# A change to a kernel

A Trainium2 kernel in raw Bass. Each change is traced through the code before it is run; then its result is given, and at the end why.

## The inputs

The reference program's inputs, by name, type and shape:

~~~text
dense_ctx: float32 [1024, 16]
ids: int32 [1024, 32]
tbl_0: float32 [12500, 16]
tbl_1: float32 [125000, 16]
tbl_2: float32 [12500, 16]
tbl_3: float32 [12500, 16]
tbl_4: float32 [1000, 16]
tbl_5: float32 [1250, 16]
tbl_6: float32 [1250, 16]
tbl_7: float32 [1250, 16]
tbl_8: float32 [125000, 16]
tbl_9: float32 [1250, 16]
tbl_10: float32 [1250, 16]
tbl_11: float32 [1250, 16]
tbl_12: float32 [1000, 16]
tbl_13: float32 [1000, 16]
tbl_14: float32 [12500, 16]
tbl_15: float32 [1000, 16]
tbl_16: float32 [1000, 16]
tbl_17: float32 [125000, 16]
tbl_18: float32 [1000, 16]
tbl_19: float32 [1000, 16]
tbl_20: float32 [12500, 16]
tbl_21: float32 [12500, 16]
tbl_22: float32 [1250, 16]
tbl_23: float32 [1250, 16]
tbl_24: float32 [1000, 16]
tbl_25: float32 [12500, 16]
tbl_26: float32 [125000, 16]
tbl_27: float32 [12500, 16]
tbl_28: float32 [12500, 16]
tbl_29: float32 [1000, 16]
tbl_30: float32 [1000, 16]
tbl_31: float32 [125000, 16]
W_top1: float32 [208, 512]
b_top1: float32 [512]
W_top2: float32 [512, 256]
b_top2: float32 [256]
W_top3: float32 [256, 1]
L0_rec_W0: float32 [32, 32, 64]
L0_rec_W1: float32 [32, 64, 64]
L0_rec_W2: float32 [32, 64, 64]
~~~

## The kernel

This version passes the check below.

~~~python
from contextlib import ExitStack
import concourse.bass as bass
from concourse import mybir
F32 = mybir.dt.float32
I32 = mybir.dt.int32
ALU = mybir.AluOpType
ACT = mybir.ActivationFunctionType
AX_X = mybir.AxisListType.X
P = 128
BATCH = 1024
FIELDS = 32
DIM = 16
HK = 64
LAYERS = 3
THREADS = 2
ROWS = 32
COLS = ROWS * DIM
UNITS = BATCH // (THREADS * ROWS)
TILES = BATCH // P
STEPS = FIELDS // 2
B_GATHER = P // FIELDS
GATHERS = ROWS // B_GATHER
Q = P // FIELDS
Q_APART = STEPS // 2
KEPT = 2 * FIELDS + Q_APART
BLOCK = 4
BLOCKS = STEPS // BLOCK
FIRST_STEP = {1: 0, 2: 2 * BLOCK}
DOUBLES = STEPS // 2
AHEAD = 2
SUM_TILES = 4
L0_STEPS = SUM_TILES + 1
PARTNER, PARTNER_APART = 4, 12
BY_PRODUCTS = frozenset((0, j) for j in range(4, 16, 2))
DVE_RING = 10
WARM_UP = 16
UNIT_SLOTS = 2 * STEPS + L0_STEPS
DELTA = 20
L2_SLOT = STEPS + L0_STEPS
LEAD = 5
SPLIT_BEGIN, SPLIT_PACE, SPLIT_L2 = DELTA - 15.5, 0.66, DELTA - 4
H1, H2 = 512, 256
REST = HK + DIM
MLP_CHUNKS = ((0, 512), (512, 384), (896, 128))
MLP_PARTS = [(layer, j) for layer, width in ((1, H1), (2, H2)) for j in range(width // HK)] + [(3, 0)]
MLP_STEPS = {1: 2, 2: H1 // P, 3: H2 // P}
MLP_LOADS = 16 * 6
def begin(c, j):
    return DELTA * c + UNIT_SLOTS * j
def split(c, j, layer):
    return (c, j) == (0, 0) and layer < 2
def sum_slot(c, j):
    if j < 0:
        return (-6, SPLIT_BEGIN + 7.5)[c]
    if j == 0:
        return begin(c, 0) + (20, 10)[c]
    return begin(c, j) + ((10, 6)[c] if j == 1 else 4)
def l0_slot(c, j):
    if j < 0:
        return (-L0_STEPS, SPLIT_L2 - 1.1)[c]
    return begin(c, j) + (26 if (c, j) == (0, 0) else STEPS)
def evac0_slot(c, j):
    if j < 0:
        return (-0.2, begin(1, 0) - 0.2)[c]
    return begin(c, j) + (32 if (c, j) == (0, 0) else 29)
def step_slot(c, j, layer, i):
    at = begin(c, j)
    if split(c, j, layer):
        return at + SPLIT_BEGIN + SPLIT_PACE * i
    if (c, j, layer) == (0, 0, 2):
        return at + SPLIT_L2 + i + (L0_STEPS if i >= 10 else 0)
    return at + (layer - 1) * L2_SLOT + i
def pool_doubles(c, j, layer):
    if j == 0 and layer == 1:
        return ()
    if j + AHEAD >= UNITS:
        return {1: (3, 6), 2: (3, 7)}[layer]
    return {1: (6,), 2: ((3, 7), (3, 7) if (0, j) in BY_PRODUCTS else (5,))[c]}[layer]
def by_pool(c, j, layer, i):
    return i // 2 in pool_doubles(c, j, layer)
def dve_positions(c, j, layer):
    return [i for i in range(STEPS) if not by_pool(c, j, layer, i)]
def dve_before(c, j, layer, i=0):
    whole = sum(len(dve_positions(c, n, l)) for n in range(j) for l in (1, 2))
    if layer == 2:
        whole += len(dve_positions(c, j, 1))
    return whole + sum(n < i for n in dve_positions(c, j, layer))
def pool_before(c, j, layer, i=0):
    whole = sum(len(pool_doubles(c, n, l)) for n in range(j) for l in (1, 2))
    if layer == 2:
        whole += len(pool_doubles(c, j, 1))
    return whole + sum(2 * d < i for d in pool_doubles(c, j, layer))
def dve_groups(c, j, layer):
    return [(i, 2) for i in range(0, STEPS, 2) if not by_pool(c, j, layer, i)]
def pairs_slot(c, j):
    return begin(c, j) + 6
def squares_before(c, j):
    return sum(1 if (d, n) in BY_PRODUCTS else 3 for n in range(j + 1) for d in range(THREADS) if (n, d) < (j, c))
def sums_before(c, j):
    return sum(4 * ((d, n) not in BY_PRODUCTS) for n in range(j + 1) for d in range(THREADS) if (n, d) < (j, c))
def products_before(c, j):
    return sum((c, n) in BY_PRODUCTS for n in range(j))
def squares_of_sums(c, j):
    return 0 if (c, j) in BY_PRODUCTS else squares_before(c, j) + 1
def mlp_plan():
    first = [begin(c, UNITS - 1) + STEPS for c in range(THREADS)]
    last = [begin(c, UNITS) for c in range(THREADS)]
    layer1, layer2 = range(H1 // HK), range(H1 // HK, (H1 + H2) // HK)
    end = len(MLP_PARTS) - 1
    runs = [(0, first[0], [(0, i) for i in layer1[0:2]]),
            (1, first[1], [(0, i) for i in layer1[2:4]]),
            (0, last[0], [(0, i) for i in layer1[4:8]] + [(0, i) for i in layer2[0:2]]),
            (1, last[1], [(0, layer2[3])] + [(1, i) for i in layer1[1::2]] + [(2, i) for i in layer1[1::2]]
             + [(1, i) for i in layer2[1::2]] + [(0, end)] + [(2, i) for i in layer2[1::2]]),
            (0, last[1], [(0, layer2[2])] + [(1, i) for i in layer1[0::2]] + [(2, i) for i in layer1[0::2]]
             + [(1, i) for i in layer2[0::2]] + [(2, i) for i in layer2[0::2]] + [(1, end), (2, end)])]
    plan, until = [], {}
    for half, at, parts in runs:
        for n, i in parts:
            steps = MLP_STEPS[MLP_PARTS[i][0]]
            one = MLP_CHUNKS[n][1] / COLS
            if i == end:
                at = max([at] + [until[n, before] for before in layer2 if (n, before) in until])
            plan.append((at, one, half, n, i))
            at += steps * one
            until[n, i] = at
    return sorted(plan)
def mlp_done_order():
    ends = [(at + one * (MLP_STEPS[MLP_PARTS[i][0]] - 1), n, i, half) for at, one, half, n, i in mlp_plan()]
    return [(end + 1.2, n, i, half) for end, n, i, half in sorted(ends, key=lambda part: part[0])]
def in_order(works):
    return [work[1:] for work in sorted(works, key=lambda work: work[0])]
def units():
    return [(c, j) for j in range(UNITS) for c in range(THREADS)]
def pe_order():
    works = []
    for c, j in [(c, -1) for c in range(THREADS)] + units():
        at = begin(c, j)
        if j >= 0:
            works += [(step_slot(c, j, layer, i), "step", c, j, layer, i) for layer in (1, 2) for i in range(STEPS)]
        if j + 1 < UNITS:
            if (c, j + 1) not in BY_PRODUCTS:
                works.append((sum_slot(c, j) + 0.5, "sums", c, j + 1, 0, 0))
            works += [(l0_slot(c, j) + i, "layer0", c, j + 1, 0, i) for i in range(L0_STEPS)]
    for number, (at, one, half, n, i) in enumerate(mlp_plan()):
        works += [(at + one * k, "mlp", number, half, n, i, k) for k in range(MLP_STEPS[MLP_PARTS[i][0]])]
    return in_order(works)
def z_slot(layer, tile):
    j = 2 * tile + 1
    return {0: evac0_slot(1, j - 1) + 4, 1: begin(1, j) + STEPS + 5, 2: begin(1, j + 1) + 2}[layer]
def act_order():
    works = []
    for c, j in [(c, -1) for c in range(THREADS)] + units():
        at = begin(c, j)
        if j >= 0:
            works.append((SPLIT_L2 - 1.1 if (c, j) == (0, 0) else at + STEPS, "finish", 1, c, j))
            works.append((at + UNIT_SLOTS, "finish", 2, c, j))
        if j + 1 < UNITS:
            works.append((sum_slot(c, j) + 1.5, "squares", 0, c, j + 1))
            works.append((evac0_slot(c, j), "finish", 0, c, j + 1))
    works += [(z_slot(layer, tile) + 1, "place", layer, tile, 0) for layer in range(LAYERS) for tile in range(TILES)]
    works += [(at, "mlp", half, n, i) for at, n, i, half in mlp_done_order()]
    return in_order(works)
def dve_order():
    works = []
    for c, j in units():
        at = begin(c, j)
        works += [(step_slot(c, j, 1, i) - LEAD, "product", c, j, 1, i, width) for i, width in dve_groups(c, j, 1)]
        earliest = SPLIT_L2 - 2 if (c, j) == (0, 0) else at + STEPS + 2.5
        works += [(max(step_slot(c, j, 2, i) - LEAD, earliest + i / 100), "product", c, j, 2, i, width)
                  for i, width in dve_groups(c, j, 2)]
        if (c, j + 1) in BY_PRODUCTS:
            works.append((pairs_slot(c, j), "pairs", c, j + 1, 0, 0, 0))
    works += [(z_slot(layer, tile), "sum", layer, tile, 0, 0, 0) for layer in range(LAYERS) for tile in range(TILES)]
    return in_order(works)
def pool_order():
    works = []
    for c, j in units():
        at = begin(c, j)
        works += [(at + 2 * d - 5, "product", c, j, 1, d) for d in pool_doubles(c, j, 1)]
        works += [(max(step_slot(c, j, 2, 2 * d) - 5, SPLIT_L2 + 1 if (c, j) == (0, 0) else at + 20), "product", c, j, 2, d)
                  for d in pool_doubles(c, j, 2)]
        if j + AHEAD < UNITS:
            first, pace = ((SPLIT_L2 + 2, 1.6), (SPLIT_L2 + 14, 1.9))[c] if j == 0 else (at - 3, 3.7)
            works += [(first + pace * e, "gather", c, j + AHEAD, 0, e) for e in range(GATHERS)]
    return in_order(works)
def sp_order():
    works = []
    for c, j in units():
        at = begin(c, j)
        if j + 1 < UNITS:
            works.append((at + 22, "block", c, j + 1, 2))
            works.append((at + 26, "block", c, j + 1, 3))
        if j + 2 < UNITS:
            works.append((at + 28, "stage", c, j + 2, 0))
            works.append((at + 30, "block", c, j + 2, 0))
            if (c, j + 2) in BY_PRODUCTS:
                works.append((at + 32, "partners", c, j + 2, 0))
            works.append((at + 34, "block", c, j + 2, 1))
    works.append((begin(0, UNITS - 1) + 1, "mlp", 0, 0, 0))
    return in_order(works)
def cin_tower(nc, dense_ctx, ids, base, table, w_top1, b_top1, w_top2, b_top2, w_top3,
              w0_ab, w0_ba, w0_diag, w0_near, w0_far, in_pair, of_field, w1, w2, ident, out):
    with ExitStack() as ctx:
        def sb(name, shape, dt=F32):
            return ctx.enter_context(nc.sbuf_tensor(name, shape, dt))
        def psum(name, shape):
            return ctx.enter_context(nc.psum_tensor(name, shape, F32))
        def sem(name):
            return ctx.enter_context(nc.semaphore(name))
        def sems(name):
            return [sem(f"{name}{c}") for c in range(THREADS)]
        x0_rows = nc.dram_tensor("x0_rows", (THREADS * UNITS * KEPT, COLS), F32, kind="Internal").ap()
        x0_wide = sb("x0_wide", [P, THREADS, 6, BLOCK * COLS])
        dve_ring = sb("dve_ring", [P, THREADS, DVE_RING, COLS])
        pool_ring = sb("pool_ring", [P, THREADS, 2, COLS])
        gathered = sb("gathered", [P, THREADS, 2, GATHERS * DIM])
        pair_squares = sb("pair_squares", [P, THREADS, SUM_TILES, COLS])
        own_squares = sb("own_squares", [P, THREADS, COLS])
        x_sb = sb("x_sb", [P, 2, THREADS, COLS])
        layer_out = sb("layer_out", [P, LAYERS, 2, COLS])
        z_half = sb("z_half", [P, LAYERS, 2, ROWS])
        features = sb("features", [P, 2, BATCH])
        w0_sb = sb("w0_sb", [P, SUM_TILES, HK])
        w0d_sb = sb("w0d_sb", [P, HK])
        w0p_sb = sb("w0p_sb", [P, SUM_TILES, HK])
        w0p_diag = sb("w0p_diag", [P, HK])
        in_pair_sb = sb("in_pair_sb", [P, P])
        w_sb = [sb(f"w_sb{l}", [P, STEPS, HK]) for l in (1, 2)]
        ident_sb = sb("ident_sb", [P, P])
        idx = sb("idx", [P, THREADS * UNITS, GATHERS], I32)
        base_sb = sb("base_sb", [P, GATHERS], I32)
        acc = [psum(f"acc{i}", [P, COLS]) for i in range(2)]
        sums_ps = psum("sums_ps", [P, 2, COLS])
        x_ps = psum("x_ps", [P, 4, COLS])
        BANK = {(2, 0): 0, (1, 1): 1, (2, 1): 2, (1, 0): 3}
        w0b_sb = pool_ring[:, 0, 0, 0:SUM_TILES * HK].rearrange("p (t k) -> p t k", k=HK)
        of_field_sb = pool_ring[:, 0, 1, :].rearrange("p (t n) -> p t n", n=P)
        w0f_sb = pool_ring[:, 1, 1, 0:SUM_TILES * HK].rearrange("p (t k) -> p t k", k=HK)
        dense = pool_ring[:, 1, 0, 0:TILES * DIM].rearrange("p (t f) -> p t f", f=DIM)
        free0 = x0_wide[:, 0, 0:2, :].rearrange("p a n -> p (a n)")
        taken = [0]
        def mlp(n, rows=P):
            taken[0] += n
            return free0[0:rows, taken[0] - n:taken[0]]
        wt1 = mlp(2 * H1).rearrange("p (c j) -> p c j", c=2)
        wt2 = mlp(H1 // P * H2).rearrange("p (c j) -> p c j", j=H2)
        wt3 = mlp(H2 // P * HK).rearrange("p (c k) -> p c k", k=HK)
        b1 = mlp(H1 // HK)
        b2 = mlp(H2 // HK)
        y_sb = mlp(BATCH, 1)
        h1 = x0_wide[:, 1, 0:2, :].rearrange("p a (c n) -> p (a c) n", n=BATCH)
        h2 = pair_squares[:, 0].rearrange("p (c s) n -> p c (s n)", c=H2 // P)
        mlp_banks = [sums_ps[:, 0, :], sums_ps[:, 1, :], x_ps[:, BANK[1, 0], :], x_ps[:, BANK[2, 0], :]]
        mlp_starts = [(n, i) for _, _, _, n, i in mlp_plan()]
        mlp_ends = [(n, i) for _, n, i, _ in mlp_done_order()]
        def mlp_bank(n, i):
            return mlp_banks[mlp_starts.index((n, i)) % len(mlp_banks)]
        def mlp_count(n, i):
            return mlp_ends.index((n, i)) + 1
        weights = sem("weights")
        weights_b = sem("weights_b")
        pair_weights = sem("pair_weights")
        step_weights = sem("step_weights")
        w0_added = sem("w0_added")
        w0_halved = sem("w0_halved")
        w0_summed = sem("w0_summed")
        idx_loaded = sem("idx_loaded")
        idx_made = sem("idx_made")
        rows_gathered = [sems(f"rows_gathered{h}_") for h in range(2)]
        x0_staged = sems("x0_staged")
        near_loaded = sems("near_loaded")
        x0_loaded = [sems(f"x0_loaded{i}_") for i in range(6)]
        sums_made = sem("sums_made")
        squares_made = sem("squares_made")
        partners_loaded = sems("partners_loaded")
        partners_placed = sems("partners_placed")
        pairs_made = sems("pairs_made")
        dve_made = sems("dve_made")
        dve_used = sems("dve_used")
        pool_made = sems("pool_made")
        pool_used = sems("pool_used")
        layer0_done = sems("layer0_done")
        x_ps_made = {l: sems(f"x_ps_made{l}_") for l in (1, 2)}
        x_sb_made = {l: sems(f"x_sb_made{l}_") for l in (1, 2)}
        out_made = [sems(f"out_made{l}_") for l in range(LAYERS)]
        z_half_made = [sem(f"z_half_made{l}") for l in range(LAYERS)]
        z_made = [sem(f"z_made{l}") for l in range(LAYERS)]
        dense_loaded = sem("dense_loaded")
        mlp_loaded = sem("mlp_loaded")
        dense_turned = sem("dense_turned")
        dense_made = sem("dense_made")
        mlp_done = sem("mlp_done")
        hidden_made = sem("hidden_made")
        y_written = sem("y_written")
        def block_slot(j, block):
            return 2 * (j % 2) + block if block < 2 else 2 + block
        def block_loads(j, block):
            return 16 * (j + 1 if block >= 2 else j // 2 + 1)
        def wait_block(eng, c, j, block):
            eng.wait_ge(x0_loaded[block_slot(j, block)][c], block_loads(j, block))
        def wait_first_step(eng, c, j):
            eng.wait_ge(near_loaded[c], 16 * (j + 1))
        def wait_layer(eng, layer, c, j):
            if layer == 0:
                eng.wait_ge(layer0_done[c], j + 1)
            elif by_pool(c, j, layer, STEPS - 1):
                eng.wait_ge(pool_used[c], pool_before(c, j, layer, STEPS))
            else:
                eng.wait_ge(dve_used[c], dve_before(c, j, layer, STEPS))
        def step_at(layer, i):
            return (FIRST_STEP[layer] + i) % STEPS
        def x0_step(c, j, layer, i, width=1):
            t = step_at(layer, i)
            return x0_wide[:, c, block_slot(j, t // BLOCK), (t % BLOCK) * COLS:(t % BLOCK + width) * COLS]
        def partner_steps(c):
            return pair_squares[:, c, SUM_TILES - 1, :]
        def sum_banks(c, j):
            if (c, j) == (1, 0):
                return BANK[1, 1]
            return BANK[2, 0] if c == 0 and j != 1 else BANK[2, 1]
        def out_half(c):
            return slice(c * HK, (c + 1) * HK)
        def made_in(c, j, layer):
            if split(c, j, layer):
                first, second = slice(0, COLS // 2), slice(COLS // 2, COLS)
                return [(first, acc[0][out_half(0), first]), (second, acc[1][out_half(1), second])]
            return [(slice(0, COLS), acc[j % 2][out_half(c), :])]
        block = ctx.enter_context(nc.Block())
        @block.sync
        def _(sp):
            def rows_of(c, j):
                return x0_rows[(THREADS * j + c) * KEPT:(THREADS * j + c + 1) * KEPT, :]
            def stage(c, j):
                sp.wait_ge(rows_gathered[j % 2][c], 16 * GATHERS * (j // 2 + 1))
                rows, wide = rows_of(c, j), GATHERS * DIM
                sp.dma_start(bass.AP(rows.tensor, rows.offset, [[wide, P], [FIELDS * COLS, 2], [1, wide]]),
                             gathered[:, c, j % 2, :].unsqueeze(1).broadcast_to([P, 2, wide])).then_inc(x0_staged[c], 16)
                again = Q_APART * B_GATHER
                sp.dma_start(bass.AP(rows.tensor, rows.offset + 2 * FIELDS * COLS, [[wide, again], [1, wide]]),
                             gathered[0:again, c, j % 2, :]).then_inc(x0_staged[c], 16)
            def load_partners(c, j):
                rows = rows_of(c, j)
                sp.wait_ge(layer0_done[c], j)
                sp.dma_start(partner_steps(c),
                             bass.AP(rows.tensor, rows.offset + PARTNER * COLS,
                                     [[COLS, FIELDS], [PARTNER_APART * COLS, Q], [1, COLS]])).then_inc(partners_loaded[c], 16)
            def load_steps(c, j, t, n, done):
                rows = rows_of(c, j)
                src = bass.AP(rows.tensor, rows.offset + t * COLS,
                              [[COLS, FIELDS], [Q_APART * COLS, Q], [1, n * COLS]])
                sp.dma_start(x0_step(c, j, 1, t, n), src).then_inc(done, 16)
            def load_first_step(c, j):
                load_steps(c, j, 0, 1, near_loaded[c])
            def load_block(c, j, blk):
                first = 1 if blk == 0 else 0
                load_steps(c, j, blk * BLOCK + first, BLOCK - first, x0_loaded[block_slot(j, blk)][c])
            def block_read(c, j, blk):
                last = (BLOCK * blk - FIRST_STEP[2]) % STEPS + BLOCK
                sp.wait_ge(dve_made[c], dve_before(c, j, 2, last))
                if pool_before(c, j, 2, last):
                    sp.wait_ge(pool_made[c], pool_before(c, j, 2, last))
            sp.dma_start(idx[:], ids).then_inc(idx_loaded, 16)
            sp.dma_start(base_sb[:], base).then_inc(idx_loaded, 16)
            sp.dma_start(dense, dense_ctx.rearrange("(t p) f -> p t f", p=P)).then_inc(dense_loaded, 16)
            sp.dma_start(ident_sb[:], ident).then_inc(weights, 16)
            sp.dma_start(w0_sb[:], w0_ab).then_inc(weights_b, 16)
            sp.dma_start(w0b_sb, w0_ba).then_inc(weights_b, 16)
            sp.dma_start(of_field_sb, of_field).then_inc(weights, 16)
            sp.dma_start(w0d_sb[:], w0_diag).then_inc(weights, 16)
            sp.dma_start(in_pair_sb[:], in_pair).then_inc(weights, 16)
            sp.dma_start(w_sb[0][:], w1).then_inc(step_weights, 16)
            sp.dma_start(w_sb[1][:], w2).then_inc(step_weights, 16)
            sp.dma_start(w0p_sb[:], w0_near).then_inc(pair_weights, 16)
            sp.dma_start(w0f_sb, w0_far).then_inc(pair_weights, 16)
            sp.dma_start(w0p_diag[:], w0_diag).then_inc(pair_weights, 16)
            stage(0, 0)
            sp.wait_ge(x0_staged[0], 32)
            load_first_step(0, 0)
            load_block(0, 0, 0)
            load_block(0, 0, 1)
            load_block(0, 0, 2)
            load_block(0, 0, 3)
            stage(1, 0)
            sp.wait_ge(x0_staged[1], 32)
            load_first_step(1, 0)
            load_block(1, 0, 0)
            load_block(1, 0, 1)
            stage(0, 1)
            sp.wait_ge(x0_staged[0], 64)
            load_first_step(0, 1)
            load_block(1, 0, 2)
            load_block(1, 0, 3)
            stage(1, 1)
            sp.wait_ge(x0_staged[1], 64)
            load_first_step(1, 1)
            load_block(0, 1, 0)
            load_block(0, 1, 1)
            load_block(1, 1, 0)
            load_block(1, 1, 1)
            for work, c, j, blk in in_order_of_sp:
                if work == "stage":
                    stage(c, j)
                elif work == "partners":
                    load_partners(c, j)
                elif work == "block":
                    if blk < 2:
                        block_read(c, j - 2, blk)
                        if blk == 0:
                            sp.wait_ge(x0_staged[c], 32 * (j + 1))
                            load_first_step(c, j)
                    else:
                        block_read(c, j - 1, blk)
                    load_block(c, j, blk)
                else:
                    block_read(0, UNITS - 2, 1)
                    sp.dma_start(wt1[:, 0, :], w_top1[0:P, :]).then_inc(mlp_loaded, 16)
                    sp.dma_start(wt1[0:REST, 1, :], w_top1[P:, :]).then_inc(mlp_loaded, 16)
                    sp.dma_start(wt2, w_top2.rearrange("(c p) j -> p c j", p=P)).then_inc(mlp_loaded, 16)
                    sp.dma_start(wt3, w_top3).then_inc(mlp_loaded, 16)
                    sp.dma_start(b1, b_top1).then_inc(mlp_loaded, 16)
                    sp.dma_start(b2, b_top2).then_inc(mlp_loaded, 16)
            for n, (first, rows) in enumerate(MLP_CHUNKS):
                sp.wait_ge(hidden_made, mlp_count(n, len(MLP_PARTS) - 1))
                sp.dma_start(out[first:first + rows, :].rearrange("n a -> a n"),
                             y_sb[:, first:first + rows]).then_inc(y_written, 16)
            sp.wait_ge(y_written, 16 * len(MLP_CHUNKS))
        @block.gpsimd
        def _(pool):
            def gather(c, j, e):
                if e == 0 and j >= 2:
                    pool.wait_ge(x0_staged[c], 32 * (j - 1))
                unit = THREADS * j + c
                pool.indirect_dma_start(
                    gathered[:, c, j % 2, e * DIM:(e + 1) * DIM], None, table,
                    bass.IndirectOffsetOnAxis(ap=idx[:, unit, e:e + 1], axis=0)).then_inc(rows_gathered[j % 2][c], 16)
            def product(c, j, layer, d):
                if d == pool_doubles(c, j, layer)[0]:
                    pool.wait_ge(x_sb_made[layer][c], 2 * (j + 1))
                if layer == 1:
                    wait_block(pool, c, j, 2 * d // BLOCK)
                n = pool_before(c, j, layer, 2 * d)
                if n:
                    pool.wait_ge(pool_used[c], n)
                nc.gpsimd.tensor_tensor(
                    pool_ring[:, c], x0_step(c, j, layer, 2 * d, 2).rearrange("p (s n) -> p s n", n=COLS),
                    x_sb[:, layer - 1, c, :].unsqueeze(1).broadcast_to([P, 2, COLS]),
                    ALU.mult).then_inc(pool_made[c], 1)
            pool.wait_ge(idx_loaded, 32)
            nc.gpsimd.tensor_tensor(idx[:, 0, :], idx[:, 0, :], base_sb[:], ALU.add).then_inc(idx_made, 1)
            pool.wait_ge(idx_made, 1)
            for e in range(GATHERS):
                gather(0, 0, e)
            rest = base_sb[:].unsqueeze(1).broadcast_to([P, THREADS * UNITS - 1, GATHERS])
            nc.gpsimd.tensor_tensor(idx[:, 1:, :], idx[:, 1:, :], rest, ALU.add).then_inc(idx_made, 1)
            pool.wait_ge(idx_made, 2)
            for c, j in ((1, 0), (0, 1), (1, 1)):
                for e in range(GATHERS):
                    gather(c, j, e)
            pool.wait_ge(w0_summed, 1)
            pool.wait_ge(w0_added, 2)
            for work, c, j, layer, i in in_order_of_pool:
                if work == "gather":
                    gather(c, j, i)
                else:
                    product(c, j, layer, i)
        @block.scalar
        def _(act):
            def squares(c, j):
                if (c, j) in BY_PRODUCTS:
                    act.wait_ge(partners_loaded[c], 16 * (products_before(c, j) + 1))
                    act.wait_ge(squares_made, squares_before(c, j))
                    nc.scalar.copy(sums_ps[:, 0, :], partner_steps(c)).then_inc(partners_placed[c], 1)
                    act.wait_ge(layer0_done[c], j)
                else:
                    act.wait_ge(sums_made, sums_before(c, j) + 4)
                    bank = sum_banks(c, j)
                    nc.scalar.activation(pair_squares[:, c, 0:2, :], x_ps[:, bank:bank + 2, :],
                                         ACT.Square).then_inc(squares_made, 1)
                    nc.scalar.activation(pair_squares[:, c, 2:4, :], sums_ps[:], ACT.Square).then_inc(squares_made, 1)
                wait_first_step(act, c, j)
                nc.scalar.activation(own_squares[:, c, :], x0_step(c, j, 1, 0), ACT.Square,
                                     scale=Q ** -0.5).then_inc(squares_made, 1)
            def finish(layer, c, j):
                h, tile = j % 2, j // 2
                wait_layer(act, layer, c, j)
                if layer == 0 and c == 0 and j > 0 and squares_of_sums(1, j):
                    act.wait_ge(squares_made, squares_of_sums(1, j))
                if layer == 0 and c == 1 and 0 < j < UNITS - 1 and squares_of_sums(0, j + 1):
                    act.wait_ge(squares_made, squares_of_sums(0, j + 1))
                if layer == 1 and j < UNITS - 1 and (c, j) != (0, 0) and squares_of_sums(c, j + 1):
                    act.wait_ge(squares_made, squares_of_sums(c, j + 1))
                if layer < 2:
                    for half in range(2):
                        for cols, part in made_in(c, j, layer):
                            done = nc.scalar.activation(x_ps[out_half(half), BANK[layer + 1, c], cols], part, ACT.Relu)
                        done.then_inc(x_ps_made[layer + 1][c], 1)
                if tile > 0:
                    act.wait_ge(z_half_made[layer], tile)
                for cols, part in made_in(c, j, layer):
                    done = nc.scalar.activation(layer_out[out_half(c), layer, h, cols], part, ACT.Relu)
                done.then_inc(out_made[layer][c], 1)
                if layer < 2:
                    act.wait_ge(out_made[layer][c], j + 1)
                    for half in range(2):
                        nc.scalar.copy(x_sb[out_half(half), layer, c, :],
                                       layer_out[out_half(c), layer, h, :]).then_inc(x_sb_made[layer + 1][c], 1)
            def place(layer, tile):
                act.wait_ge(z_half_made[layer], tile + 1)
                rows = slice(HK, P) if layer == 1 else slice(0, HK)
                to = features[rows, layer // 2, tile * P:(tile + 1) * P].rearrange("k (h c r) -> k h c r", h=2, c=2)
                for c in range(THREADS):
                    nc.scalar.copy(to[:, :, c, :], z_half[out_half(c), layer, :, :]).then_inc(z_made[layer], 1)
            def hidden(half, n, i):
                (layer, j), (first, rows) = MLP_PARTS[i], MLP_CHUNKS[n]
                act.wait_ge(mlp_done, mlp_count(n, i))
                bank = mlp_bank(n, i)
                if layer == 3:
                    nc.scalar.copy(y_sb[:, first:first + rows], bank[half * HK:half * HK + 1, 0:rows]).then_inc(hidden_made, 1)
                else:
                    bias, dst = ((b1, h1), (b2, h2))[layer - 1]
                    nc.scalar.activation(dst[out_half(j % 2), j // 2, first:first + rows], bank[out_half(half), 0:rows],
                                         ACT.Relu, bias=bias[out_half(half), j:j + 1]).then_inc(hidden_made, 1)
            act.wait_ge(w0_added, 1)
            nc.scalar.mul(w0_sb[:], w0_sb[:], 0.5).then_inc(w0_halved, 1)
            act.wait_ge(dense_turned, 1)
            for h in range(2):
                nc.scalar.copy(features[HK:REST, 1, h * COLS:(h + 1) * COLS], sums_ps[0:DIM, h, :]).then_inc(dense_made, 1)
            for work, *at in in_order_of_act:
                if work == "squares":
                    squares(*at[1:])
                elif work == "finish":
                    finish(*at)
                elif work == "place":
                    place(*at[:2])
                else:
                    hidden(*at)
        @block.vector
        def _(dve):
            def product(c, j, layer, i, width):
                if i == dve_groups(c, j, layer)[0][0]:
                    dve.wait_ge(x_ps_made[layer][c], 2 * (j + 1))
                if layer == 1 and (i % BLOCK == 0 or by_pool(c, j, layer, i - 1)):
                    wait_block(dve, c, j, i // BLOCK)
                    if i == 0:
                        wait_first_step(dve, c, j)
                n = dve_before(c, j, layer, i)
                if n + width > DVE_RING:
                    dve.wait_ge(dve_used[c], n + width - DVE_RING)
                slot = n % DVE_RING
                nc.vector.tensor_tensor(
                    dve_ring[:, c, slot:slot + width, :],
                    x0_step(c, j, layer, i, width).rearrange("p (s n) -> p s n", n=COLS),
                    x_ps[:, BANK[layer, c], :].unsqueeze(1).broadcast_to([P, width, COLS]),
                    ALU.mult).then_inc(dve_made[c], width)
            def pairs(c, j):
                wait_first_step(dve, c, j)
                wait_block(dve, c, j, 0)
                dve.wait_ge(partners_placed[c], products_before(c, j) + 1)
                dve.wait_ge(layer0_done[c], j)
                nc.vector.tensor_tensor(
                    pair_squares[:, c],
                    x0_step(c, j, 1, 0, SUM_TILES).rearrange("p (s n) -> p s n", n=COLS),
                    sums_ps[:, 0, :].unsqueeze(1).broadcast_to([P, SUM_TILES, COLS]),
                    ALU.mult).then_inc(pairs_made[c], 1)
            def sum_over_d(layer, tile):
                for c in range(THREADS):
                    dve.wait_ge(out_made[layer][c], 2 * tile + 2)
                if tile > 0:
                    dve.wait_ge(z_made[layer], 2 * tile)
                nc.vector.tensor_reduce(z_half[:, layer].rearrange("p h r -> p (h r)"),
                                        layer_out[:, layer].rearrange("p h (r d) -> p (h r) d", d=DIM),
                                        AX_X, ALU.add).then_inc(z_half_made[layer], 1)
            dve.wait_ge(weights_b, 32)
            nc.vector.tensor_tensor(w0_sb[:], w0_sb[:], w0b_sb, ALU.add).then_inc(w0_added, 1)
            dve.wait_ge(dense_made, 2)
            dve.wait_ge(w0_summed, 1)
            nc.vector.tensor_tensor(w0d_sb[:], w0d_sb[:], sums_ps[:, 0, 0:HK], ALU.subtract).then_inc(w0_added, 1)
            dve.wait_ge(pair_weights, 48)
            nc.vector.tensor_tensor(w0p_sb[:], w0p_sb[:], w0f_sb, ALU.add).then_inc(w0_added, 1)
            for work, c, j, layer, i, width in in_order_of_dve:
                if work == "product":
                    product(c, j, layer, i, width)
                elif work == "pairs":
                    pairs(c, j)
                else:
                    sum_over_d(c, j)
        @block.tensor
        def _(pe):
            def sums(c, j):
                wait_first_step(pe, c, j)
                if squares_before(c, j):
                    pe.wait_ge(squares_made, squares_before(c, j))
                for d in range(THREADS):
                    if products_before(d, j + (d < c)):
                        pe.wait_ge(pairs_made[d], products_before(d, j + (d < c)))
                if c == 0 and j > 1:
                    pe.wait_ge(dve_made[0], dve_before(0, j - 1, 1))
                    pe.wait_ge(dve_made[1], dve_before(1, j - 2, 2))
                if c == 1 and j > 0 or (c, j) == (0, 1):
                    pe.wait_ge(dve_made[0], dve_before(0, j - 1, 2))
                    if j > 1:
                        pe.wait_ge(dve_made[1], dve_before(1, j - 1, 1))
                bank = sum_banks(c, j)
                for q in range(SUM_TILES):
                    to = x_ps[:, bank + q, :] if q < 2 else sums_ps[:, q - 2, :]
                    rows = slice(q * FIELDS, (q + 1) * FIELDS)
                    nc.tensor.matmul(to, in_pair_sb[rows, :], x0_step(c, j, 1, 0)[rows, :],
                                     start=True, stop=True).then_inc(sums_made, 1)
            def accumulate(c, j, layer, w, x, first, last):
                for cols, part in made_in(c, j, layer):
                    done = nc.tensor.matmul(part, w, x[:, cols], start=first, stop=last)
                return done
            def layer0(c, j, i):
                if i == 0 and j > 1:
                    pe.wait_ge(out_made[2][c], j - 1)
                if i == 0 and (c, j) == (1, 1):
                    pe.wait_ge(out_made[1][0], 1)
                by_products = (c, j) in BY_PRODUCTS
                if by_products and i == 0:
                    pe.wait_ge(pairs_made[c], products_before(c, j) + 1)
                if by_products and i == SUM_TILES:
                    pe.wait_ge(squares_made, squares_before(c, j) + 1)
                if not by_products and i != 1:
                    pe.wait_ge(squares_made, squares_before(c, j) + (1, 0, 2, 2, 3)[i])
                if i < SUM_TILES:
                    w = (w0p_sb if by_products else w0_sb)[:, i, :]
                    accumulate(c, j, 0, w, pair_squares[:, c, i, :], i == 0, False)
                else:
                    w = w0p_diag if by_products else w0d_sb
                    accumulate(c, j, 0, w[:], own_squares[:, c, :], False, True).then_inc(layer0_done[c], 1)
            def step(c, j, layer, i):
                if i == 0:
                    pe.wait_ge(out_made[layer - 1][c], j + 1)
                if (c, j, layer, i) == (0, 0, 1, 0):
                    pe.wait_ge(step_weights, 32)
                w = w_sb[layer - 1][:, step_at(layer, i), :]
                first, last = i == 0, i == STEPS - 1
                if by_pool(c, j, layer, i):
                    if i % 2 == 0:
                        pe.wait_ge(pool_made[c], pool_before(c, j, layer, i) + 1)
                    done = accumulate(c, j, layer, w, pool_ring[:, c, i % 2, :], first, last)
                    if i % 2:
                        done.then_inc(pool_used[c], 1)
                else:
                    at, width = [group for group in dve_groups(c, j, layer) if group[0] <= i][-1]
                    n = dve_before(c, j, layer, at)
                    if i == at:
                        pe.wait_ge(dve_made[c], n + width)
                    done = accumulate(c, j, layer, w, dve_ring[:, c, n % DVE_RING + i - at, :], first, last)
                    if i == at + width - 1:
                        done.then_inc(dve_used[c], width)
            def mlp_step(number, half, n, i, k):
                (layer, j), (first, rows) = MLP_PARTS[i], MLP_CHUNKS[n]
                cols, w_cols = slice(first, first + rows), slice(j * HK, (j + 1) * HK)
                bank = mlp_bank(n, i)[out_half(half), 0:rows]
                if number == 0 and k == 0:
                    pe.wait_ge(mlp_loaded, MLP_LOADS)
                    pe.wait_ge(squares_made, squares_before(0, UNITS))
                    pe.wait_ge(dve_made[1], dve_before(1, UNITS - 2, 2, STEPS))
                    pe.wait_ge(pool_made[1], pool_before(1, UNITS - 2, 2, STEPS))
                    pe.wait_ge(dve_made[0], dve_before(0, UNITS - 1, 2))
                if number == len(mlp_banks) - 1 and k == 0:
                    pe.wait_ge(dve_made[0], dve_before(0, UNITS - 1, 2, STEPS))
                if number >= len(mlp_banks) and k == 0:
                    pe.wait_ge(hidden_made, mlp_count(*mlp_starts[number - len(mlp_banks)]))
                if layer == 1:
                    if k == 0:
                        for l in range(LAYERS):
                            pe.wait_ge(z_made[l], 2 * (first + rows) // P)
                    rows_in = slice(0, REST if k else P)
                    w, x = wt1[rows_in, k, w_cols], features[rows_in, k, cols]
                elif layer == 2:
                    for before in (2 * k, 2 * k + 1):
                        pe.wait_ge(hidden_made, mlp_count(n, MLP_PARTS.index((1, before))))
                    w, x = wt2[:, k, w_cols], h1[:, k, cols]
                else:
                    for before in (2 * k, 2 * k + 1):
                        pe.wait_ge(hidden_made, mlp_count(n, MLP_PARTS.index((2, before))))
                    w, x = wt3[:, k, :], h2[:, k, cols]
                done = nc.tensor.matmul(bank, w, x, start=(k == 0), stop=(k == MLP_STEPS[layer] - 1))
                if k == MLP_STEPS[layer] - 1:
                    done.then_inc(mlp_done, 1)
            pe.wait_ge(dense_loaded, 16)
            pe.wait_ge(weights, 16 * 4)
            for t in range(TILES):
                last = nc.tensor.matmul(sums_ps[0:DIM, t // 4, t % 4 * P:(t % 4 + 1) * P],
                                        dense[:, t, :], ident_sb[:], start=True, stop=True)
            last.then_inc(dense_turned, 1)
            pe.wait_ge(w0_halved, 1)
            pe.wait_ge(dense_made, 2)
            for t in range(SUM_TILES):
                last = nc.tensor.matmul(sums_ps[:, 0, 0:HK], of_field_sb[:, t, :], w0_sb[:, t, :],
                                        start=(t == 0), stop=(t == SUM_TILES - 1))
            last.then_inc(w0_summed, 1)
            pe.wait_ge(rows_gathered[0][0], 16 * GATHERS)
            for _ in range(WARM_UP):
                nc.tensor.matmul(acc[1][:, 0:P], ident_sb[:], ident_sb[:], start=True, stop=True)
            pe.wait_ge(w0_added, 3)
            for work, *at in in_order_of_pe:
                if work == "sums":
                    sums(*at[:2])
                elif work == "layer0":
                    layer0(at[0], at[1], at[3])
                elif work == "step":
                    step(*at)
                else:
                    mlp_step(*at)
in_order_of_pe, in_order_of_act, in_order_of_dve = pe_order(), act_order(), dve_order()
in_order_of_pool, in_order_of_sp = pool_order(), sp_order()
def kernel(**inputs):
    import numpy as np
    import concourse.bacc as bacc
    from concourse.bass_utils import run_bass_kernel_spmd
    w0 = np.asarray(inputs["L0_rec_W0"])
    p, step = np.meshgrid(np.arange(P), np.arange(STEPS), indexing="ij")
    field_at = (p // Q + step + Q_APART * (p % Q)) % FIELDS
    field = field_at[:, 0]
    a, b = np.triu_indices(FIELDS, 1)
    slot = np.arange(len(a))
    arrays = {"w0_diag": w0[field, field], "ident": np.eye(P, dtype=np.float32)}
    for name, values in (("w0_ab", w0[a, b]), ("w0_ba", w0[b, a])):
        tiles = np.zeros((P, SUM_TILES, HK), np.float32)
        tiles[slot % P, slot // P] = values
        arrays[name] = tiles
    m, t, q = np.meshgrid(np.arange(FIELDS), np.arange(SUM_TILES), np.arange(Q), indexing="ij")
    near, far = (m + Q_APART * q + t) % FIELDS, (m + PARTNER + PARTNER_APART * q) % FIELDS
    twice = ((far - near) % FIELDS == FIELDS // 2) & (near > far)
    for name, (first, second) in (("w0_near", (near, far)), ("w0_far", (far, near))):
        tiles = np.where(twice[..., None], np.float32(0), w0[first, second])
        arrays[name] = tiles.transpose(0, 2, 1, 3).reshape(P, SUM_TILES, HK)
    arrays["of_field"] = np.zeros((P, SUM_TILES, P), np.float32)
    arrays["of_field"][slot % P, slot // P] = (a[:, None] == field) | (b[:, None] == field)
    arrays["in_pair"] = np.concatenate([arrays["of_field"][:, q, q * FIELDS:(q + 1) * FIELDS].T for q in range(Q)])
    for name in ("b_top1", "b_top2"):
        arrays[name] = np.tile(np.asarray(inputs[name]).reshape(-1, HK).T, (2, 1))
    arrays["W_top3"] = np.zeros((P, H2 // P, HK), np.float32)
    arrays["W_top3"][:, :, 0] = np.asarray(inputs["W_top3"]).reshape(-1, P).T
    for name in ["dense_ctx", "W_top1", "W_top2"]:
        arrays[name] = np.asarray(inputs[name])
    tables = [np.asarray(inputs[f"tbl_{f}"]) for f in range(FIELDS)]
    arrays["table"] = np.concatenate(tables)
    starts = np.concatenate([[0], np.cumsum([len(rows) for rows in tables])[:-1]]).astype(np.int32)
    arrays["base"] = np.repeat(np.repeat(starts, B_GATHER)[:, None], GATHERS, axis=1)
    ids = np.asarray(inputs["ids"]).reshape(THREADS * UNITS, B_GATHER, GATHERS, FIELDS)
    arrays["ids"] = ids.transpose(3, 1, 0, 2).reshape(P, THREADS * UNITS, GATHERS)
    for layer in (1, 2):
        arrays[f"w{layer}"] = np.asarray(inputs[f"L0_rec_W{layer}"])[field_at, p % HK]
    nc = bacc.Bacc("TRN2", target_bir_lowering=False, num_devices=1)
    ap, feed = {}, {}
    for name, value in arrays.items():
        feed[f"in_{name}"] = np.ascontiguousarray(value)
        ap[name] = nc.dram_tensor(f"in_{name}", value.shape, mybir.dt.from_np(value.dtype), kind="ExternalInput").ap()
    out = nc.dram_tensor("out_y", (BATCH, 1), F32, kind="ExternalOutput").ap()
    cin_tower(nc, ap["dense_ctx"], ap["ids"], ap["base"], ap["table"], ap["W_top1"], ap["b_top1"],
              ap["W_top2"], ap["b_top2"], ap["W_top3"], ap["w0_ab"], ap["w0_ba"], ap["w0_diag"], ap["w0_near"], ap["w0_far"],
              ap["in_pair"], ap["of_field"],
              ap["w1"], ap["w2"], ap["ident"], out)
    result = run_bass_kernel_spmd(nc, [feed], core_ids=[0])
    return result.results[0]["out_y"]
~~~

## The check

Each version is built for the chip and then run in the instruction-level simulator with its race detector on. The run must end, and the outputs must be finite and agree with the reference within bounds. A version can fail by a data race, a semaphore race, a deadlock, NaN or inf, wrong values, a read of memory that it has not written, or a refusal by the build. The simulator fills memory that was never written with NaN and refuses most reads of bytes that still belong to an earlier tile.

## Change 1, to the kernel above

~~~diff
--- before.py
+++ after.py
@@ -25,19 +25,19 @@
 KEPT = 2 * FIELDS + Q_APART
 BLOCK = 4
 BLOCKS = STEPS // BLOCK
-FIRST_STEP = {1: 0, 2: 2 * BLOCK}
+FIRST_STEP = {1: 0, 2: BLOCK}
 DOUBLES = STEPS // 2
 AHEAD = 2
 SUM_TILES = 4
 L0_STEPS = SUM_TILES + 1
 PARTNER, PARTNER_APART = 4, 12
 BY_PRODUCTS = frozenset((0, j) for j in range(4, 16, 2))
-DVE_RING = 10
+DVE_RING = 12
 WARM_UP = 16
 UNIT_SLOTS = 2 * STEPS + L0_STEPS
 DELTA = 20
 L2_SLOT = STEPS + L0_STEPS
-LEAD = 5
+LEAD, LEAD_FOUR = 5, 6
 SPLIT_BEGIN, SPLIT_PACE, SPLIT_L2 = DELTA - 15.5, 0.66, DELTA - 4
 H1, H2 = 512, 256
 REST = HK + DIM
@@ -54,7 +54,7 @@
         return (-6, SPLIT_BEGIN + 7.5)[c]
     if j == 0:
         return begin(c, 0) + (20, 10)[c]
-    return begin(c, j) + ((10, 6)[c] if j == 1 else 4)
+    return begin(c, j) + ((10, 8)[c] if j == 1 else 8)
 def l0_slot(c, j):
     if j < 0:
         return (-L0_STEPS, SPLIT_L2 - 1.1)[c]
@@ -91,9 +91,18 @@
         whole += len(pool_doubles(c, j, 1))
     return whole + sum(2 * d < i for d in pool_doubles(c, j, layer))
 def dve_groups(c, j, layer):
-    return [(i, 2) for i in range(0, STEPS, 2) if not by_pool(c, j, layer, i)]
+    groups, i, n = [], 0, dve_before(c, j, layer)
+    while i < STEPS:
+        if by_pool(c, j, layer, i):
+            i += 2
+            continue
+        four = i > 0 and i % BLOCK == 0 and not by_pool(c, j, layer, i + 2) and n % DVE_RING + BLOCK <= DVE_RING
+        groups.append((i, BLOCK if four else 2))
+        i += groups[-1][1]
+        n += groups[-1][1]
+    return groups
 def pairs_slot(c, j):
-    return begin(c, j) + 6
+    return begin(c, j) + 9
 def squares_before(c, j):
     return sum(1 if (d, n) in BY_PRODUCTS else 3 for n in range(j + 1) for d in range(THREADS) if (n, d) < (j, c))
 def sums_before(c, j):
@@ -165,9 +174,9 @@
     works = []
     for c, j in units():
         at = begin(c, j)
-        works += [(step_slot(c, j, 1, i) - LEAD, "product", c, j, 1, i, width) for i, width in dve_groups(c, j, 1)]
+        works += [(step_slot(c, j, 1, i) - (LEAD if width == 2 else LEAD_FOUR), "product", c, j, 1, i, width) for i, width in dve_groups(c, j, 1)]
         earliest = SPLIT_L2 - 2 if (c, j) == (0, 0) else at + STEPS + 2.5
-        works += [(max(step_slot(c, j, 2, i) - LEAD, earliest + i / 100), "product", c, j, 2, i, width)
+        works += [(max(step_slot(c, j, 2, i) - (LEAD if width == 2 else LEAD_FOUR), earliest + i / 100), "product", c, j, 2, i, width)
                   for i, width in dve_groups(c, j, 2)]
         if (c, j + 1) in BY_PRODUCTS:
             works.append((pairs_slot(c, j), "pairs", c, j + 1, 0, 0, 0))
@@ -189,14 +198,12 @@
     for c, j in units():
         at = begin(c, j)
         if j + 1 < UNITS:
-            works.append((at + 22, "block", c, j + 1, 2))
-            works.append((at + 26, "block", c, j + 1, 3))
+            works += [(at + L2_SLOT + BLOCK * blk + 1, "block", c, j + 1, blk) for blk in range(1, BLOCKS)]
         if j + 2 < UNITS:
             works.append((at + 28, "stage", c, j + 2, 0))
-            works.append((at + 30, "block", c, j + 2, 0))
             if (c, j + 2) in BY_PRODUCTS:
                 works.append((at + 32, "partners", c, j + 2, 0))
-            works.append((at + 34, "block", c, j + 2, 1))
+            works.append((at + UNIT_SLOTS, "block", c, j + 2, 0))
     works.append((begin(0, UNITS - 1) + 1, "mlp", 0, 0, 0))
     return in_order(works)
 def cin_tower(nc, dense_ctx, ids, base, table, w_top1, b_top1, w_top2, b_top2, w_top3,
@@ -211,7 +218,7 @@
         def sems(name):
             return [sem(f"{name}{c}") for c in range(THREADS)]
         x0_rows = nc.dram_tensor("x0_rows", (THREADS * UNITS * KEPT, COLS), F32, kind="Internal").ap()
-        x0_wide = sb("x0_wide", [P, THREADS, 6, BLOCK * COLS])
+        x0_wide = sb("x0_wide", [P, THREADS, BLOCKS + 1, BLOCK * COLS])
         dve_ring = sb("dve_ring", [P, THREADS, DVE_RING, COLS])
         pool_ring = sb("pool_ring", [P, THREADS, 2, COLS])
         gathered = sb("gathered", [P, THREADS, 2, GATHERS * DIM])
@@ -238,19 +245,15 @@
         of_field_sb = pool_ring[:, 0, 1, :].rearrange("p (t n) -> p t n", n=P)
         w0f_sb = pool_ring[:, 1, 1, 0:SUM_TILES * HK].rearrange("p (t k) -> p t k", k=HK)
         dense = pool_ring[:, 1, 0, 0:TILES * DIM].rearrange("p (t f) -> p t f", f=DIM)
-        free0 = x0_wide[:, 0, 0:2, :].rearrange("p a n -> p (a n)")
-        taken = [0]
-        def mlp(n, rows=P):
-            taken[0] += n
-            return free0[0:rows, taken[0] - n:taken[0]]
-        wt1 = mlp(2 * H1).rearrange("p (c j) -> p c j", c=2)
-        wt2 = mlp(H1 // P * H2).rearrange("p (c j) -> p c j", j=H2)
-        wt3 = mlp(H2 // P * HK).rearrange("p (c k) -> p c k", k=HK)
-        b1 = mlp(H1 // HK)
-        b2 = mlp(H2 // HK)
-        y_sb = mlp(BATCH, 1)
-        h1 = x0_wide[:, 1, 0:2, :].rearrange("p a (c n) -> p (a c) n", n=BATCH)
-        h2 = pair_squares[:, 0].rearrange("p (c s) n -> p c (s n)", c=H2 // P)
+        free = [x0_wide[:, c, 0, :] for c in range(THREADS)]
+        wt1 = free[0][:, 0:2 * H1].rearrange("p (c j) -> p c j", c=2)
+        wt2 = free[0][:, 2 * H1:].rearrange("p (c j) -> p c j", j=H2)
+        wt3 = sb("wt3", [P, H2 // P, HK])
+        b1 = sb("b1", [P, H1 // HK])
+        b2 = sb("b2", [P, H2 // HK])
+        y_sb = sb("y_sb", [1, BATCH])
+        h1 = [part[:, n * BATCH:(n + 1) * BATCH] for part in (free[1], x0_wide[:, 0, 2, :]) for n in range(2)]
+        h2 = [pair_squares[:, 0, 2 * n:2 * n + 2, :].rearrange("p s n -> p (s n)") for n in range(H2 // P)]
         mlp_banks = [sums_ps[:, 0, :], sums_ps[:, 1, :], x_ps[:, BANK[1, 0], :], x_ps[:, BANK[2, 0], :]]
         mlp_starts = [(n, i) for _, _, _, n, i in mlp_plan()]
         mlp_ends = [(n, i) for _, n, i, _ in mlp_done_order()]
@@ -270,7 +273,7 @@
         rows_gathered = [sems(f"rows_gathered{h}_") for h in range(2)]
         x0_staged = sems("x0_staged")
         near_loaded = sems("near_loaded")
-        x0_loaded = [sems(f"x0_loaded{i}_") for i in range(6)]
+        x0_loaded = [sems(f"x0_loaded{i}_") for i in range(BLOCKS + 1)]
         sums_made = sem("sums_made")
         squares_made = sem("squares_made")
         partners_loaded = sems("partners_loaded")
@@ -294,9 +297,9 @@
         hidden_made = sem("hidden_made")
         y_written = sem("y_written")
         def block_slot(j, block):
-            return 2 * (j % 2) + block if block < 2 else 2 + block
+            return j % 2 if block == 0 else 1 + block
         def block_loads(j, block):
-            return 16 * (j + 1 if block >= 2 else j // 2 + 1)
+            return 16 * (j // 2 + 1 if block == 0 else j + 1)
         def wait_block(eng, c, j, block):
             eng.wait_ge(x0_loaded[block_slot(j, block)][c], block_loads(j, block))
         def wait_first_step(eng, c, j):
@@ -395,31 +398,28 @@
             sp.wait_ge(x0_staged[1], 64)
             load_first_step(1, 1)
             load_block(0, 1, 0)
-            load_block(0, 1, 1)
             load_block(1, 1, 0)
-            load_block(1, 1, 1)
             for work, c, j, blk in in_order_of_sp:
                 if work == "stage":
                     stage(c, j)
                 elif work == "partners":
                     load_partners(c, j)
                 elif work == "block":
-                    if blk < 2:
+                    if blk == 0:
                         block_read(c, j - 2, blk)
-                        if blk == 0:
-                            sp.wait_ge(x0_staged[c], 32 * (j + 1))
-                            load_first_step(c, j)
+                        sp.wait_ge(x0_staged[c], 32 * (j + 1))
+                        load_first_step(c, j)
                     else:
                         block_read(c, j - 1, blk)
                     load_block(c, j, blk)
                 else:
-                    block_read(0, UNITS - 2, 1)
+                    block_read(0, UNITS - 2, 0)
                     sp.dma_start(wt1[:, 0, :], w_top1[0:P, :]).then_inc(mlp_loaded, 16)
                     sp.dma_start(wt1[0:REST, 1, :], w_top1[P:, :]).then_inc(mlp_loaded, 16)
                     sp.dma_start(wt2, w_top2.rearrange("(c p) j -> p c j", p=P)).then_inc(mlp_loaded, 16)
-                    sp.dma_start(wt3, w_top3).then_inc(mlp_loaded, 16)
-                    sp.dma_start(b1, b_top1).then_inc(mlp_loaded, 16)
-                    sp.dma_start(b2, b_top2).then_inc(mlp_loaded, 16)
+                    sp.dma_start(wt3[:], w_top3).then_inc(mlp_loaded, 16)
+                    sp.dma_start(b1[:], b_top1).then_inc(mlp_loaded, 16)
+                    sp.dma_start(b2[:], b_top2).then_inc(mlp_loaded, 16)
             for n, (first, rows) in enumerate(MLP_CHUNKS):
                 sp.wait_ge(hidden_made, mlp_count(n, len(MLP_PARTS) - 1))
                 sp.dma_start(out[first:first + rows, :].rearrange("n a -> a n"),
@@ -519,7 +519,7 @@
                     nc.scalar.copy(y_sb[:, first:first + rows], bank[half * HK:half * HK + 1, 0:rows]).then_inc(hidden_made, 1)
                 else:
                     bias, dst = ((b1, h1), (b2, h2))[layer - 1]
-                    nc.scalar.activation(dst[out_half(j % 2), j // 2, first:first + rows], bank[out_half(half), 0:rows],
+                    nc.scalar.activation(dst[j // 2][out_half(j % 2), first:first + rows], bank[out_half(half), 0:rows],
                                          ACT.Relu, bias=bias[out_half(half), j:j + 1]).then_inc(hidden_made, 1)
             act.wait_ge(w0_added, 1)
             nc.scalar.mul(w0_sb[:], w0_sb[:], 0.5).then_inc(w0_halved, 1)
@@ -662,6 +662,7 @@
                     pe.wait_ge(dve_made[0], dve_before(0, UNITS - 1, 2))
                 if number == len(mlp_banks) - 1 and k == 0:
                     pe.wait_ge(dve_made[0], dve_before(0, UNITS - 1, 2, STEPS))
+                    pe.wait_ge(pool_made[0], pool_before(0, UNITS - 1, 2, STEPS))
                 if number >= len(mlp_banks) and k == 0:
                     pe.wait_ge(hidden_made, mlp_count(*mlp_starts[number - len(mlp_banks)]))
                 if layer == 1:
@@ -673,11 +674,11 @@
                 elif layer == 2:
                     for before in (2 * k, 2 * k + 1):
                         pe.wait_ge(hidden_made, mlp_count(n, MLP_PARTS.index((1, before))))
-                    w, x = wt2[:, k, w_cols], h1[:, k, cols]
+                    w, x = wt2[:, k, w_cols], h1[k][:, cols]
                 else:
                     for before in (2 * k, 2 * k + 1):
                         pe.wait_ge(hidden_made, mlp_count(n, MLP_PARTS.index((2, before))))
-                    w, x = wt3[:, k, :], h2[:, k, cols]
+                    w, x = wt3[:, k, :], h2[k][:, cols]
                 done = nc.tensor.matmul(bank, w, x, start=(k == 0), stop=(k == MLP_STEPS[layer] - 1))
                 if k == MLP_STEPS[layer] - 1:
                     done.then_inc(mlp_done, 1)
~~~

### Trace

1. The hunks in order.
   - `FIRST_STEP[2]` goes 8 to 4, `DVE_RING` 10 to 12, and `LEAD_FOUR` = 6 is added.
   - `sum_slot` goes from +6/+4 to +8 for most units. This moves "sums" on PE and "squares" on ACT.
   - `dve_groups` may return width 4. `pairs_slot` goes +6 to +9. DVE sort keys use `LEAD_FOUR`.
   - SP order: blocks 1..3 of j+1 at +26, +30, +34. Block 0 of j+2 moves from +30 to +37. Stage stays at +28 and partners at +32.
   - `x0_wide` goes from 6 slots to 5. The second half of `h1` is re-placed, `h1` and `h2` become lists, and `wt3`, `b1`, `b2`, `y_sb` become own tensors.
   - `x0_loaded` has 5 entries, with new `block_slot` and `block_loads`. The prologue no longer loads block 1 of unit 1.
   - The `block_read` choice changes and the MLP load waits on block 0. A `pool_made[0]` wait is added, and `h1[k]`, `h2[k]` are indexed as lists.

2. Space per partition. `x0_wide` falls from 98304 to 81920 B and `dve_ring` rises from 40960 to 49152 B. The new tensors take 512 + 32 + 16 + 4096 = 4656 B. The net is -3536 B, so the footprint shrinks.

3. Layer 2 order. `step_at(2, i)` = (4 + i) % 16, so the blocks are read 1, 2, 3, 0. `last = (BLOCK * blk - FIRST_STEP[2]) % STEPS + BLOCK` gives 4, 8, 12 for blocks 1, 2, 3 and 16 for block 0. Weights use the same `step_at`, so each product meets its own weight.

4. Can a four-wide group cross a block or the ring end? It needs `i % BLOCK == 0`, and `step_at` is then a multiple of 4, so it stays within one block. The test `n % DVE_RING + BLOCK <= DVE_RING` keeps slots inside 12. The count rises by `width` on `dve_made` and on `dve_used`, and PE waits for `n + width` at `i == at`. A ring threshold `n + width - 12` that falls mid-group only waits for that older group's end, which lies before n. This closes.

5. Block slots. Block 0 alternates slots 0 and 1 with j, and blocks 1..3 take slots 2..4 once per unit. Counts `16 * (j // 2 + 1)` and `16 * (j + 1)` agree with that. Slot 2 for (0, 1) block 1 is loaded after `block_read(0, 0, 1)`, that is after the layer 2 products up to i = 4. Layer 1 of that unit ran earlier. No overwrite is found.

6. ACT order with the moved `sum_slot`. ACT's work list has `(sum_slot(c, j) + 1.5, "squares", 0, c, j + 1)` and `(evac0_slot(c, j), "finish", 0, c, j + 1)`. The passing slots are computed first, for (1, 2) and (0, 2):
   - `begin(1, 1)` = 57, so squares(1, 2) stood at 57 + 6 + 1.5 = 64.5.
   - `evac0_slot(0, 1)` = 37 + 29 = 66 for finish(0, 0, 2).
   - Squares came first.

   After the change squares(1, 2) stands at 57 + 8 + 1.5 = 66.5, and finish(0, 0, 2) is still at 66. The two have swapped.

7. Does the swap matter? `finish` holds: `if layer == 0 and c == 0 and j > 0 and squares_of_sums(1, j): act.wait_ge(squares_made, squares_of_sums(1, j))`. (1, 2) is not in `BY_PRODUCTS`, which has only c = 0, so the value is `squares_before(1, 2) + 1`. The earlier units are (0,0), (1,0), (0,1), (1,1), (0,2), each with 3 squares and none by products, so the wait is for 16.

8. Who can bring `squares_made` to 16? Only the three activations in `squares` increment it, all on ACT. Before slot 66 ACT has issued squares for these units:
   - (0, 0) at -4.5 and (1, 0) at 13.5
   - (0, 1) at 21.5 and (1, 1) at 31.5
   - (0, 2) at 37 + 10 + 1.5 = 48.5

   That makes 15. The sixteenth is the first activation of squares(1, 2), at slot 66.5, behind the wait on the same in-order stream. ACT waits for its own later instruction, and nothing else can free it.

9. Is the pair (0, 1)/(1, 1) affected earlier? finish(0, 0, 1) sits at `evac0_slot(0, 0)` = 32 and squares(1, 1) at 20 + 10 + 1.5 = 31.5, so that order holds. For a middle unit, j = 8, finish(0, 0, 8) is at 259 + 29 = 288 and squares(1, 8) at 279 + 9.5 = 288.5. The last unit, j = 15, gives 547 against 547.5. Every unit from 2 on has the swap.

10. The other engines. Once ACT stops there, layer 1 of (0, 2) never gets `x_ps_made[1][0]` = 6, so DVE and PE stop at its products and steps. SP stops at a `block_read` that needs them.

11. SP order of partners. `load_partners` waits only for `layer0_done[c]` and reads `x0_rows` of its unit. The `x0_staged` wait on SP was in the block 0 work at +30, between stage (+28) and partners (+32). It now comes at +37. For (0, 4) the order is stage(0, 4) at 102, block(0, 3, 2) at 104, partners(0, 4) at 106. Only a `dve_made`/`pool_made` wait lies between. The DMA page of the Trainium skill says a DMA reading what an earlier one wrote needs that DMA's completion semaphore, so this is an unordered DRAM read. It also needs `layer0_done[0]` = 4, that is layer 0 of (0, 3), which the stopped ACT prevents.

12. MLP placement. `wt1` takes 1024 and `wt2` 1024 of the 2048 elements in slot 0 of thread 0. `h1` uses slot 0 of thread 1 and slot 2 of thread 0. The last layer 2 reads of (0, 15) in slot 2 (block 1) end at i = 4, and PE's `dve_made[0]` wait at number 3 covers STEPS. `hidden` indexes `dst[j // 2]`, with 4 entries for `h1` and 2 for `h2`. No fault is found here.

13. Weighing. The missing staging wait before `partners` is a real unordered read, but it lies at unit (0, 4), behind a stop at (0, 2). The ACT self-wait follows from fixed program order and holds on every schedule. The forecast is that the run stops with ACT waiting for `squares_made` to pass 15, and all engines hang.

Verdict before the run: it deadlocks (chance of passing: 2 in 100).

### Result

The version deadlocked.

~~~text
DeadlockException: Deadlock detected!
simulate(): machine quiescent with 21 timeline(s) still parked — deadlock:
  Core 0: ACT waits for an instruction of its own.
  Core 0: ACT is stuck at I-1791 (Ac
~~~

## Trying a fix

Steps 6 to 8 found it: "ACT waits for an instruction of its own" is likely finish(0, 0, 2) at 66 needing count 16 from squares(1, 2) at 66.5. The message is cut after I-1791. Thread 1 needs an earlier `sum_slot`; step 11's unordered read needs a staging wait.

~~~diff
--- before.py
+++ after.py
@@ -55,5 +55,5 @@
     if j == 0:
         return begin(c, 0) + (20, 10)[c]
-    return begin(c, j) + ((10, 8)[c] if j == 1 else 8)
+    return begin(c, j) + (10 if (c, j) == (0, 1) else (8, 7)[c])
 def l0_slot(c, j):
     if j < 0:
@@ -345,4 +345,5 @@
             def load_partners(c, j):
                 rows = rows_of(c, j)
+                sp.wait_ge(x0_staged[c], 32 * (j + 1))
                 sp.wait_ge(layer0_done[c], j)
                 sp.dma_start(partner_steps(c),
~~~

Thread 1's squares now stand at begin(0, j) + 28.5, before `finish` at +29; thread 0's stay at +9.5, before thread 1's `finish` at +12. The first step is issued on SP before the sums that need it. The partners wait counts only stages already issued on SP, so it cannot block. No space is added. The remaining risk is a race in the five-slot layout or the four-wide groups that the deadlock hid; recounting found none. Chance of passing: 86 in 100.

The patched version passed the check.

The run confirms that the deadlock is gone; the patched version was not run on a chip. The patch cures both faults and keeps the change's aim, apart from one slot for thread 1's sums and squares, for example squares(1, 2) from 66.5 to 65.5. No run tested the staging wait alone. In the forecast, "thread 0's stay at +9.5" is false for j = 1: squares(0, 2) stand at 37 + 11.5 = 48.5, still before `finish` at 49. Its "begin(0, j) + 28.5" does not hold for j = 0: squares(1, 1) stay at 31.5, before `finish` at 32.

## Why change 1 failed

The deciding rule comes from the code: an engine cannot pass a wait that only its own later instruction satisfies. The wait in `finish` stands in the passing kernels too, where the earlier slot for squares protected it.

A chip would hang too: the PSUM page calls the ScalarE queue strict FIFO, and the hangs page lists unsatisfiable semaphore waits as a cause (not run).

The trace in hindsight. The trace's forecast was right. Steps 6 to 8 decided it, and their numbers recount correctly, as do 288 against 288.5 and 547 against 547.5 in step 9.

Step 12 is false in "end at i = 4": layer 2 reads block 1 at i = 0 to 3, so the last is i = 3. Its conclusion stands. Step 5's "up to i = 4" holds only as an exclusive bound.

Step 10 is right about DVE, which stops at the first layer 1 product of (0, 2), slot 69, but wrong about PE and SP. PE stops earlier than the steps of (0, 2) at slot 74: layer 0 of (1, 2), at 57 + 16 = 73, waits for `squares_made` to reach 16. SP stops at block 1 of (1, 2), slot 57 + 26 = 83, whose `block_read(1, 1, 1)` needs layer 2 products of (1, 1), which stand on DVE behind the product of (0, 2). The hang of all three still follows from ACT's stop.

Step 11's second fault, partners read without a wait for staging, is real in the printed code but lay behind the stop, so no run showed it. The patched version has the wait. The deadlock settles nothing about steps 4, 5 and 12; the patched version keeps those lines and passed the simulator.

To carry over. When a slot constant that sorts an engine's work list is changed, compare the new key with every item on that same engine that waits for the moved item's semaphore. Follow waits through other engines too, since such a circle can also close across several engines. Also check which wait leaves its place when a neighbouring work item, such as the block 0 load here, moves past a reader.
